# A change to a kernel

A Trainium2 kernel in raw Bass. Each change is traced through the code before it is run; then its result is given, and at the end why.

## The inputs

The reference program's inputs, by name, type and shape:

~~~text
x: float32 [16, 128, 256]
ctx_1024: float32 [16, 128, 256]
L0_attn_Wq: float32 [256, 1024]
L0_attn_Wk: float32 [256, 1024]
L0_attn_Wv: float32 [256, 1024]
L0_attn_Wg: float32 [256, 1024]
L0_attn_Wo: float32 [1024, 256]
L0_xattn_W: float32 [256, 256]
L0_ffn_gate_w: float32 [8, 256]
L0_ffn_down_w: float32 [8, 64, 256]
L0_ffn_down_b: float32 [8, 64]
L0_ffn_up_w: float32 [8, 256, 64]
L0_ffn_up_b: float32 [8, 256]
~~~

## The kernel

This version passes the check below. Parts that the changes do not touch are left out, as marked.

~~~python
from contextlib import ExitStack
import numpy as np
import concourse.bass as bass
from concourse import mybir
P = 128
F32 = mybir.dt.float32
F32R = mybir.dt.float32r
U32 = mybir.dt.uint32
ALU = mybir.AluOpType
ACT = mybir.ActivationFunctionType
AX = mybir.AxisListType.X
LN_EPS = 1e-5
NORM_EPS = 1e-12
TOPW_EPS = 1e-8
LEVELS = 7
BLOCK = 32
OUTER = LEVELS - 1
INNER = 5
KEEPS = 6
def shape_constants(sequences):
    ident = np.eye(P, dtype=np.float32)
    s = np.arange(P)[:, None] % BLOCK
    t = np.arange(BLOCK)[None, :]
    owned = [s == t] + [((s >> (l + 1)) == (t >> (l + 1))) & ((s >> l) % 2 == 0) & ((t >> l) % 2 == 1)
                        for l in range(INNER)]
    owned = np.stack([np.tile(m, (1, sequences)) for m in owned], axis=1).astype(np.float32)
    lanes = np.stack([np.arange(P) % (P // 2), np.arange(P)], axis=1).astype(np.float32)
    return ident, owned, lanes
def decoder_kernel(nc, x, ctx, ctxT, wq, wk, wv, wg, wo, xwT, gateT, expert, up_b,
                   ident_c, owned_c, lanes_c, out):
    B, T, D = x.shape
    H = wq.shape[1] // P
    KC = D // P
    GB = 4
    NG = B // GB
    N = GB * T
    U = NG * H
    E = gateT.shape[1]
    BN = expert.shape[0] // E
    TOP_K = 2
    assert T == P and D == 256 and N == 512 and E == 8 and TOP_K * BN == P and H == 8
    with ExitStack() as stack:
        def sb(name, shape, dt=F32):
            return stack.enter_context(nc.sbuf_tensor(name, shape, dt))
        def bank(name):
            return stack.enter_context(nc.psum_tensor(name, [P, 512], F32))
        def sem(name):
            return stack.enter_context(nc.semaphore(name))
        HI, LO = 0, 1
# ... lines 50 to 52 left out
        xw_sb = sb("xw_sb", [P, KC, D])
        gate_sb = sb("gate_sb", [P, KC, E])
        upb_sb = sb("upb_sb", [P, D])
        ident = sb("ident", [P, P])
        N_IN = GB * BLOCK
        owned = sb("owned", [P, 1 + INNER, N_IN])
        lanes = sb("lanes", [P, 2])
        ones = sb("ones", [P, 1])
        scratch = sb("scratch", [P, 1])
        warm = sb("warm", [P, 1])
        neg_half = sb("neg_half", [P, 8])
        x_buf = sb("x_buf", [P, 2, GB, D])
        ctx_sb = sb("ctx_sb", [P, GB, D])
# ... lines 66 to 76 left out
        states = sb("states", [P, OUTER, 2, N])
# ... lines 78 to 86 left out
        rowsT = sb("rowsT", [P, KC, N])
# ... lines 88 to 90 left out
        hidden = probs
# ... lines 92 to 102 left out
        top_idx = sb("top_idx", [P, GB, 8], U32)
        row_idx = sb("row_idx", [P, GB], U32)
        top_sum = sb("top_sum", [P, GB])
        top_w = sb("top_w", [P, GB, TOP_K])
        weight_k = sb("weight_k", [P, GB, TOP_K])
        weight_e = sb("weight_e", [P, GB])
        weight_col = sb("weight_col", [P, GB])
        sel = sb("sel", [P, GB, 2 * D + 1])
        downT = sb("downT", [P, GB, KC, P])
        stage_k, stage_g, stage_q = (
            states[:, 2 * k:2 * k + 2].rearrange("p l a n -> p (l a n)") for k in range(3))
        stage_v = v_sb[:].rearrange("p r b h v -> p (r b h v)")
        staged = ((wk_sb, stage_k), (wg_sb, stage_g), (wq_sb, stage_q), (wv_sb, stage_v))
        lo_bank, hi_bank, acc0, acc1 = (bank(n) for n in ("lo_bank", "hi_bank", "acc0", "acc1"))
        accs = (acc0, acc1)
        ring = tuple(bank("ring%d" % k) for k in range(4))
        AT_NEAR, AT_FAR, AT_NORM = 2 * N_IN, 2 * N_IN + 2 * BLOCK, 2 * N_IN + 6 * BLOCK
        w_hi, w_split, xT_hi, xT_lo = sem("w_hi"), sem("w_split"), sem("xT_hi"), sem("xT_lo")
        wk_in, wg_in, wq_in, wv_in = (sem(n) for n in ("wk_in", "wg_in", "wq_in", "wv_in"))
        w_in, c_in, ctx_in, ctxT_in, out_free = (
            sem(n) for n in ("w_in", "c_in", "ctx_in", "ctxT_in", "out_free"))
        sel_in = (sem("sel_in0"), sem("sel_in1"))
        x_in = (sem("x_in0"), sem("x_in1"))
        ident_in, consts_set = sem("ident_in"), sem("consts_set")
        g_mm, q_mm, k_mm, v_mm, norm_mm, level_mm, o_mm, oT_mm, wo_mm, tail_mm = (
            sem(n) for n in ("g_mm", "q_mm", "k_mm", "v_mm", "norm_mm", "level_mm", "o_mm", "oT_mm", "wo_mm",
                             "tail_mm"))
        alpha_set, q_set, q_sq_set, k_set, k_sq_set, carry_set, near_out, attnT_set, oT_set = (
            sem(n) for n in ("alpha_set", "q_set", "q_sq_set", "k_set", "k_sq_set", "carry_set", "near_out",
                             "attnT_set", "oT_set"))
# ... lines 133 to 136 left out
        x2T_set, probs_set, probsT_set, x3T_set, keys_set, downT_set, gelu_set, gate_exp_set = (
            sem(n) for n in ("x2T_set", "probs_set", "probsT_set", "x3T_set", "keys_set", "downT_set", "gelu_set",
                             "gate_exp_set"))
# ... lines 140 to 142 left out
        small, idx_set, weight_e_set, up_set, out_set = (
            sem(n) for n in ("small", "idx_set", "weight_e_set", "up_set", "out_set"))
        half_mm, half_out, half_row, half_rstd = (
            (sem(n + "0"), sem(n + "1")) for n in ("half_mm", "half_out", "half_row", "half_rstd"))
        def tail_slot(n, place):
            i, h = divmod(n, H)
            t = i - 1
            found = []
            if place == "S" and h == 3 and t >= 0:
                found = [("scores", t, 0)]
            if place == "S" and h == 4 and t >= 0:
                found = [("cross", t, 0), ("cross", t, 1)]
            if place == "B" and h == 4 and t >= 0:
                found = [("x3T", t, 0), ("x3T", t, 1)]
            if place == "S" and h == 0 and i >= 2:
                found = [("hid", i - 2, 0)]
            if place == "A" and h == 2 and t >= 0:
                found = [("x2T", t, 0), ("x2T", t, 1)]
            if place == "A" and h == 3:
                found = [("probsT", t, 0)] if t >= 0 else []
                found += [("xT", i + 1, 0), ("xT", i + 1, 1)] if i + 1 < NG else []
            if place == "S" and h == 6 and t >= 0:
                found = [("gate", t, 0)]
            if place == "A" and h in (6, 7):
                found = [("keys", i, h - 6)]
            if place == "B" and h == 7 and t >= 0:
                found = [("downT", t, 0), ("downT", t, 1)]
            if place == "B" and h == 0 and i >= 2:
                found = [("up", i - 2, 0), ("up", i - 2, 1)]
            return found
        def fill_order():
            order = [("xT", 0, 0), ("xT", 0, 1), ("k", 0), ("g", 0), ("q", 0), ("k", 1)]
            for n in range(U + 1):
                order.extend(tail_slot(n, "S"))
                if n < U:
                    order.append(("v", n))
                if n + 1 < U:
                    order.extend([("g", n + 1), ("q", n + 1)])
                if n >= 2:
                    order.append(("oT", n - 2))
                if n + 2 < U:
                    order.append(("k", n + 2))
                if n < U:
                    order.extend(tail_slot(n, "A"))
                if n >= 1:
                    order.append(("o", n - 1))
                if n < U:
                    order.extend(tail_slot(n, "B"))
            order.append(("oT", U - 1))
            order.extend(tail_slot(U, "B"))
            order.extend((kind, NG - 1, z) for kind in ("gate", "downT") for z in range(2))
            return order
        ORDER = fill_order()
        FILL = {name: j for j, name in enumerate(ORDER)}
        TAIL = {}
        for name in ORDER:
            if len(name) == 3:
                TAIL[name] = len(TAIL) + 1
        def freed_by(name):
            kind, n = name[0], name[1]
            if len(name) == 2:
                return {"g": (alpha_set, n + 1), "q": (q_sq_set, n + 1), "k": (k_sq_set, n + 1), "v": (v_set, n + 1),
                        "o": (o_set, n + 1), "oT": (oT_set, n + 1)}[kind]
            pair = 2 * n + name[2] + 1
            return {"xT": (xT_lo, pair), "x2T": (x2T_set, pair), "scores": (probs_set, n + 1),
                    "probsT": (probsT_set, n + 1), "cross": (cross_set, pair), "x3T": (x3T_set, pair),
                    "gate": (logits_in, n + 1 + name[2]), "keys": (keys_set, pair), "downT": (downT_set, pair),
                    "hid": (gelu_set, n + 1), "up": (out_set, pair)}[kind]
        def ring_of(name):
            return ring[FILL[name] % 4]
        NORMS = [("x", 0)]
# ... lines 214 to 217 left out
        NORM_AT = {name: j for j, name in enumerate(NORMS)}
        (MM_WO, MM_X2T, MM_SCORES, MM_PT, MM_AV, MM_POOL, MM_X3T, MM_HID, MM_UP) = range(1, 10)
        (TO_X2T, TO_PROBS, TO_PT, TO_X3T, TO_GELU) = range(1, 6)
        (AT_MID, AT_STATS, AT_MEAN, AT_VAR, AT_XN, AT_MAX, AT_NEG_MAX, AT_RSUM,
         AT_SUM2, AT_STATS2, AT_MEAN2, AT_VAR2, AT_XN2) = range(1, 14)
        half_bank = ((acc0, lo_bank), (acc1, hi_bank))
        last_rows = x_buf[:, (NG - 1) % 2]
        def positive(engine, s, value):
            if value > 0:
                engine.wait_ge(s, value)
        def view(tensor, start, dims):
            whole = tensor[:]
            return bass.AP(whole.tensor, whole.offset + start, [list(whole.ap[0])] + dims)
        def state_at(n, l):
            if l == 0:
                return state0, (n % 2) * N, (2 + n % 3) * N
            return states, (l - 1) * 2 * N, (l - 1) * 2 * N + N
        def halves(n, l, w, decays):
            tensor, q, k = state_at(n, l)
            first, second = (q + w, k) if decays else (q, k + w)
            return view(tensor, first, [[second - first, 2], [2 * w, N // (2 * w)], [1, w]])
        RUNS = ((0, 2), (1, 3, 4), (5, 6))
        DONE = {l: j + 1 for j, l in enumerate(l for run in RUNS for l in run)}
        LO_KEPT = 4
        def span_at(l):
            return 0 if l < 2 else 2 * (N // 2 - N // 2 ** l)
        N_W, N_C = 16 * 4, 16 * 2
        block = stack.enter_context(nc.Block())
        @block.sync
        def _(sp):
            def load_x(i):
                sp.dma_start(x_buf[:, i % 2], x[GB * i:GB * i + GB].rearrange("b t d -> t b d")).then_inc(x_in[i % 2], 16)
            def load_ctxT(i):
                for c in range(KC):
                    sp.dma_start(ctxT_sb[:, c], ctxT[GB * i:GB * i + GB, P * c:P * c + P].rearrange("b p t -> p b t")
                                 ).then_inc(ctxT_in, 16)
            def load_ctx(i):
                sp.dma_start(ctx_sb[:], ctx[GB * i:GB * i + GB].rearrange("b t d -> t b d")).then_inc(ctx_in, 16)
            def store(t, z):
                sp.wait_ge(out_set, 2 * t + z + 1)
                b = GB * t + 2 * z
                rows = x_mid if t < NG - 1 else last_rows
                sp.dma_start(out[b:b + 2].rearrange("b t d -> t b d"), rows[:, 2 * z:2 * z + 2]).then_inc(out_free, 16)
            load_x(0)
            sp.dma_start(ident[:], ident_c).then_inc(ident_in, 16)
            for dst, src, s in ((stage_k, wk, wk_in), (stage_g, wg, wg_in), (stage_q, wq, wq_in),
                                (stage_v, wv, wv_in)):
                sp.dma_start(dst.rearrange("p (c n) -> p c n", c=KC),
                             src.rearrange("(c p) n -> p c n", p=P)).then_inc(s, 16)
            for dst, src in ((owned, owned_c), (lanes, lanes_c)):
                sp.dma_start(dst[:], src).then_inc(c_in, 16)
            sp.dma_start(wo_sb[:], wo.rearrange("(h p) n -> p h n", p=P)).then_inc(w_in, 16)
            load_x(1)
            for dst, src in ((xw_sb, xwT), (gate_sb, gateT)):
                sp.dma_start(dst[:], src.rearrange("(c p) n -> p c n", p=P)).then_inc(w_in, 16)
            sp.dma_start(upb_sb[:], up_b).then_inc(w_in, 16)
            load_ctxT(0)
            load_ctx(0)
            for i in range(1, NG):
                sp.wait_ge(tail_mm, TAIL["keys", i - 1, 1])
                load_ctxT(i)
                if i >= 2:
                    store(i - 2, 0)
                    store(i - 2, 1)
                if i + 1 < NG:
                    sp.wait_ge(mid_set, 2 * i)
                    load_x(i + 1)
                sp.wait_ge(tail_mm, TAIL["cross", i - 1, 1])
                load_ctx(i)
            for t in (NG - 2, NG - 1):
                store(t, 0)
                store(t, 1)
            sp.wait_ge(out_free, 16 * 2 * NG)
        @block.gpsimd
        def _(pool):
            nc.gpsimd.memset(neg_half[:], -0.5)
            nc.gpsimd.memset(ones[:], 1.0)
            nc.gpsimd.memset(blocks[:], 0.0)
            nc.gpsimd.memset(attnT[:], 0.0).then_inc(consts_set, 1)
            pool.wait_ge(consts_set, 1)
            def ln_power(name):
                at = NORM_AT[name]
                pool.wait_ge(ln_var, at + 1)
                nc.gpsimd.tensor_tensor(rstd[:], var_eps[:], neg_half[:, 0:GB], ALU.pow).then_inc(ln_rstd, 1)
            def reciprocal_norms(m):
                pool.wait_ge(norm_sq_set, m + 3)
                positive(pool, o_set, m - 2)
                positive(pool, v_set, m - 1)
                if m + 2 < U:
                    nc.gpsimd.tensor_tensor(rnorm[:, m % 4, GB:2 * GB], norm_sq[:, GB:2 * GB],
                                            neg_half[:, GB:2 * GB], ALU.pow).then_inc(rk_set, 1)
                if m >= -1:
                    nc.gpsimd.tensor_tensor(rnorm[:, m % 4, 0:GB], norm_sq[:, 0:GB], neg_half[:, 0:GB],
                                            ALU.pow).then_inc(rq_set, 1)
            def fetch_experts(t, sequences, k=0):
                pool.wait_ge(idx_set, t + 1 + k)
                positive(pool, out_set, 2 * t)
                for b in sequences:
                    nc.gpsimd.indirect_dma_start(
                        sel[:, b], None, expert,
                        bass.IndirectOffsetOnAxis(ap=row_idx[:, b:b + 1], axis=0)).then_inc(sel_in[b // 2], 16)
            ln_power(("x", 0))
            reciprocal_norms(-2)
            reciprocal_norms(-1)
            for n in range(U):
                i, h = divmod(n, H)
                if h == 7 and i > 0:
                    pool.wait_ge(norm_mm, n + 2)
                    fetch_experts(i - 1, (1,))
                if 1 <= n:
                    reciprocal_norms(n - 1)
                if h == 2 and i > 0:
                    ln_power(("mid", i - 1))
                if h == 2 and i + 1 < NG:
                    ln_power(("x", i + 1))
                if h == 4 and i > 0:
                    ln_power(("cross", i - 1))
                if h == 6 and i > 0:
                    fetch_experts(i - 1, (0,))
                if h == 7 and i > 0:
                    for run, b in ((RUNS[0], 2), (RUNS[1], 3)):
                        pool.wait_ge(level_mm, LEVELS * n + DONE[run[-1]])
                        fetch_experts(i - 1, (b,))
            for z, step in ((0, 1), (1, 1), (0, 2), (1, 2)):
                pool.wait_ge(half_row[z], AT_VAR if step == 1 else AT_VAR2)
                nc.gpsimd.tensor_tensor(rstd[:, 2 * z:2 * z + 2], var_eps[:, 2 * z:2 * z + 2], neg_half[:, 0:2],
                                        ALU.pow).then_inc(half_rstd[z], 1)
            for z in range(2):
                fetch_experts(NG - 1, (2 * z, 2 * z + 1), z)
        @block.scalar
        def _(act):
            def alpha_out(n):
                act.wait_ge(g_mm, n + 1)
                positive(act, q0_set, n)
                positive(act, decayed, OUTER * (n - 1) + 1)
                nc.scalar.activation(alpha[:], ring_of(("g", n))[:], ACT.Sigmoid).then_inc(alpha_set, 1)
            def q_out(n):
                act.wait_ge(q_mm, n + 1)
# ... lines 356 to 369 left out
            def carry(n, l):
                if n > 0:
                    act.wait_ge(level_mm, LEVELS * (n - 1) + DONE[l])
                if l == 1:
                    act.wait_ge(q0_set, n + 1)
# ... lines 375 to 384 left out
            def expand_wide(n):
                act.wait_ge(level_mm, LEVELS * (n + 1))
                act.wait_ge(norm_mm, min(n + 3, U + 1))
                positive(act, o_mm, n)
# ... lines 389 to 405 left out
            def oT_out(n):
                act.wait_ge(oT_mm, n + 1)
                nc.scalar.copy(oT_sb[:, n % 2], ring_of(("oT", n))[:]).then_inc(oT_set, 1)
            def tail_to(dst, name, s):
                act.wait_ge(tail_mm, TAIL[name])
                nc.scalar.copy(dst, ring_of(name)[:]).then_inc(s, 1)
            def xT_upper(i):
                for c in range(KC):
                    tail_to(xnT[:, i % 2, HI, c], ("xT", i, c), xT_hi)
# ... lines 415 to 421 left out
            def gate_exp_out(t, of=slice(0, GB), k=0):
                act.wait_ge(logits_set, t + 1 + k)
                nc.scalar.activation(gate_exp[:, of], logits[:, of], ACT.Exp).then_inc(gate_exp_set, 1)
            def downT_out(t, z):
                tail_to(downT[:, 2 * z:2 * z + 2].rearrange("p b c n -> p (b c n)"), ("downT", t, z), downT_set)
# ... lines 427 to 459 left out
            def split_weights(k):
                act.wait_ge((wk_in, wg_in, wq_in, wv_in)[k], 16)
                parts, whole = staged[k]
                nc.scalar.copy(parts[:, HI].rearrange("p c n -> p (c n)"), whole).then_inc(w_hi, 1)
# ... lines 464 to 505 left out
            def half_rows(z, step):
                act.wait_ge(half_mm[z], MM_X2T if step == TO_X2T else MM_X3T)
                nc.scalar.copy(rowsT[:, :, 2 * T * z:2 * T * z + 2 * T],
                               half_bank[z][1][:].rearrange("p (c n) -> p c n", c=KC)).then_inc(half_out[z], 1)
            def half_probs(z):
                act.wait_ge(half_row[z], AT_NEG_MAX)
                for m in range(2):
                    b = 2 * z + m
                    last = nc.scalar.activation(probs[:, b], half_bank[z][0][:, T * m:T * m + T], ACT.Exp,
                                                bias=neg_max[:, b:b + 1], accum_out=prob_sum[:, b:b + 1])
                last.then_inc(half_out[z], 1)
            def half_probsT(z):
                act.wait_ge(half_mm[z], MM_PT)
                nc.scalar.copy(probsT[:, 2 * z:2 * z + 2],
                               half_bank[z][1][:, 0:2 * T].rearrange("p (b t) -> p b t", b=2)).then_inc(half_out[z], 1)
            def half_gelu(z):
                act.wait_ge(half_mm[z], MM_HID)
                for m in range(2):
                    b = 2 * z + m
                    last = nc.scalar.activation(hidden[:, b], half_bank[z][1][:, T * m:T * m + T], ACT.Gelu,
                                                bias=sel[:, b, 2 * D:2 * D + 1])
                last.then_inc(half_out[z], 1)
            t = NG - 1
            half_rows(0, TO_X2T)
            half_rows(1, TO_X2T)
            act.wait_ge(tail_mm, TAIL["up", t - 1, 1])
            half_probs(0)
            half_probsT(0)
            half_probs(1)
            half_probsT(1)
            for z in range(2):
                half_rows(z, TO_X3T)
                gate_exp_out(t, slice(2 * z, 2 * z + 2), z)
            nc.scalar.activation(warm[:], neg_half[:, 0:1], ACT.Gelu)
            downT_out(t, 0)
            half_gelu(0)
            downT_out(t, 1)
            half_gelu(1)
        @block.vector
        def _(dve):
            def wait_first(s, value):
                dve.wait_ge(s, value)
                nc.vector.memset(scratch[:], 0.0)
            def ln_variance(name, src):
# ... lines 550 to 558 left out
                dve.wait_ge(ln_stat, 2 * at + 2)
                nc.vector.tensor_scalar(var_eps[:], mean_var[:, :, 1], LN_EPS, None, ALU.add).then_inc(ln_var, 1)
            def ln_normalize(name, src, read):
                dve.wait_ge(ln_rstd, NORM_AT[name] + 1)
                if read is not None:
                    dve.wait_ge(tail_mm, TAIL[read])
                for b in range(GB):
                    last = nc.vector.tensor_scalar(xn[:, b], src[:, b], mean_var[:, b, 0:1], rstd[:, b:b + 1],
                                                   ALU.subtract, ALU.mult)
                last.then_inc(ln_out, 1)
            def decay(n, l):
                if n > 0:
                    dve.wait_ge(level_mm, LEVELS * (n - 1) + DONE[l])
                if l == 1:
                    dve.wait_ge(q0_set, n + 1)
# ... lines 574 to 578 left out
                if l < OUTER:
                    w = 2 ** (l - 1)
                    src, dst = (halves(n, m, w, True) for m in (l - 1, l))
                    by = view(alpha if l == 1 else spans, span_at(l - 1), [[1, 2], [2, N // (2 * w)], [0, w]])
                    nc.vector.tensor_tensor(dst, src, by, ALU.mult).then_inc(decayed, 1)
                else:
                    for operand, at, span in ((0, T - BLOCK, 2), (1, 0, 1)):
# ... lines 586 to 599 left out
            KEPT = ((lo_bank, 0, 0), (lo_bank, 1, 1), (lo_bank, 2, 3), (lo_bank, 3, 5), (hi_bank, 0, 2), (hi_bank, 1, 4))
# ... lines 601 to 657 left out
            def probs_rsum(t):
                dve.wait_ge(probs_set, t + 1)
                nc.vector.reciprocal(prob_rsum[:], prob_sum[:]).then_inc(rsum_set, 1)
            def cross_residual(t):
                dve.wait_ge(rsum_set, t + 1)
                for z in range(2):
                    dve.wait_ge(tail_mm, TAIL["cross", t, z])
                    src = ring_of(("cross", t, z))
                    for m in range(2):
# ... lines 667 to 671 left out
            def xT_lower(i):
                for c in range(KC):
                    dve.wait_ge(xT_hi, KC * i + c + 1)
                    nc.vector.tensor_tensor(xnT[:, i % 2, LO, c], ring_of(("xT", i, c))[:],
                                            xnT[:, i % 2, HI, c].bitcast(F32), ALU.subtract).then_inc(xT_lo, 1)
            def pool_rows(t):
                dve.wait_ge(x3T_set, KC * (t + 1))
                nc.vector.tensor_reduce(pooled[:], rowsT[:].rearrange("p c (b t) -> p c b t", b=GB), AX,
                                        ALU.add).then_inc(pooled_set, 1)
            def gate_products(t, of=slice(0, GB)):
                count = of.stop - of.start
                positive(dve, logits_in, t)
                nc.vector.tensor_tensor(gated[:, :, of], pooled[:, :, of].unsqueeze(3).broadcast_to([P, KC, count, E]),
                                        gate_sb[:].unsqueeze(2).broadcast_to([P, KC, count, E]),
                                        ALU.mult).then_inc(gated_set, 1)
            def gate_logits(t, of=slice(0, GB), k=0):
                count = of.stop - of.start
                dve.wait_ge(tail_mm, TAIL["gate", t, k])
                nc.vector.tensor_scalar(logits[:, of].rearrange("p b e -> p (b e)"),
                                        ring_of(("gate", t, k))[:, 0:count * E], 1.0 / T, None,
                                        ALU.mult).then_inc(logits_in, 1)
                dve.wait_ge(logits_in, t + 1 + k)
                nc.vector.tensor_reduce(gate_max[:, of], logits[:, of], AX, ALU.max).then_inc(gate_max_set, 1)
                dve.wait_ge(gate_max_set, t + 1 + k)
                nc.vector.tensor_tensor(logits[:, of], logits[:, of],
                                        gate_max[:, of].unsqueeze(2).broadcast_to([P, count, E]),
                                        ALU.subtract).then_inc(logits_set, 1)
            steps = [0]
            def link(ins, plain=False):
                ins.then_inc(small, 1)
                steps[0] += 1
                (wait_first if plain else dve.wait_ge)(small, steps[0])
            def choose(t, of=slice(0, GB), k=0):
                count = of.stop - of.start
                dve.wait_ge(gate_exp_set, t + 1 + k)
                link(nc.vector.tensor_reduce(gate_sum[:, of], gate_exp[:, of], AX, ALU.add))
                link(nc.vector.reciprocal(gate_sum[:, of], gate_sum[:, of]))
                link(nc.vector.tensor_tensor(gate_exp[:, of], gate_exp[:, of],
                                             gate_sum[:, of].unsqueeze(2).broadcast_to([P, count, E]), ALU.mult), True)
                for b in range(of.start, of.stop):
                    ins = nc.vector.max(top_val[:, b], gate_exp[:, b])
                link(ins, True)
                for b in range(of.start, of.stop):
                    ins = nc.vector.max_index(top_idx[:, b], top_val[:, b], gate_exp[:, b])
                link(ins)
                for z in range(2):
                    positive(dve, sel_in[z], 16 * 2 * t)
                for j in range(TOP_K):
                    of_k = slice(BN * j, BN * j + BN)
                    ins = nc.vector.tensor_scalar(row_idx[of_k, of], top_idx[of_k, of, j], float(BN), lanes[of_k, 0:1],
                                                  ALU.mult, ALU.add)
                ins.then_inc(idx_set, 1)
            def choice_weights(t, of=slice(0, GB)):
                count = of.stop - of.start
                link(nc.vector.tensor_tensor(top_sum[:, of], top_val[:, of, 0], top_val[:, of, 1], ALU.add))
                link(nc.vector.tensor_scalar(top_sum[:, of], top_sum[:, of], TOPW_EPS, None, ALU.add))
                link(nc.vector.reciprocal(top_sum[:, of], top_sum[:, of]))
                nc.vector.tensor_scalar(weight_k[:, of], top_idx[:, of, 0:TOP_K], lanes[:, 1:2], None, ALU.is_equal)
                link(nc.vector.tensor_tensor(top_w[:, of], top_val[:, of, 0:TOP_K],
                                             top_sum[:, of].unsqueeze(2).broadcast_to([P, count, TOP_K]), ALU.mult))
                for j in range(TOP_K):
                    of_k = slice(BN * j, BN * j + BN)
                    nc.vector.tensor_copy(weight_col[of_k, of], top_w[of_k, of, j])
                link(nc.vector.tensor_tensor(weight_k[:, of], weight_k[:, of], top_w[:, of], ALU.mult))
                nc.vector.tensor_tensor(weight_e[:, of], weight_k[:, of, 0], weight_k[:, of, 1],
                                        ALU.add).then_inc(weight_e_set, 1)
            def weigh_up(t, of=slice(0, GB), k=0):
                for z in range(2):
                    if of.start <= 2 * z < of.stop:
                        dve.wait_ge(sel_in[z], 16 * 2 * (t + 1))
                dve.wait_ge(weight_e_set, t + 1 + k)
                up = sel[:, of, D:2 * D]
                nc.vector.tensor_tensor(up, up, weight_col[:, of].unsqueeze(2).broadcast_to([P, of.stop - of.start, D]),
                                        ALU.mult).then_inc(up_set, 1)
            def last_residual(t):
                for z in range(2):
                    dve.wait_ge(tail_mm, TAIL["up", t, z])
                    two = slice(2 * z, 2 * z + 2)
                    nc.vector.tensor_tensor(x_mid[:, two], ring_of(("up", t, z))[:].rearrange("p (b d) -> p b d", b=2),
                                            x_mid[:, two], ALU.add).then_inc(out_set, 1)
            def tail_part(n, place):
                i, h = divmod(n, H)
# ... lines 754 to 844 left out
            def done(ins, z):
                ins.then_inc(half_row[z], 1)
# ... lines 847 to 872 left out
            def half_xn(z, count):
                dve.wait_ge(half_rstd[z], count)
                for b in (2 * z, 2 * z + 1):
                    ins = nc.vector.tensor_scalar(xn[:, b], last_rows[:, b], mean_var[:, b, 0:1], rstd[:, b:b + 1],
                                                  ALU.subtract, ALU.mult)
                done(ins, z)
            def half_max(z):
                two = slice(2 * z, 2 * z + 2)
                dve.wait_ge(half_mm[z], MM_SCORES)
                scores = half_bank[z][0][:, 0:2 * T].rearrange("p (b t) -> p b t", b=2)
                done(nc.vector.tensor_reduce(row_max[:, two], scores, AX, ALU.max), z)
                dve.wait_ge(half_row[z], AT_MAX)
                done(nc.vector.tensor_scalar(neg_max[:, two], row_max[:, two], -1.0, None, ALU.mult), z)
            def half_rsum(z):
                two = slice(2 * z, 2 * z + 2)
                dve.wait_ge(half_out[z], TO_PROBS)
                done(nc.vector.reciprocal(prob_rsum[:, two], prob_sum[:, two]), z)
            def half_gate_products(z):
                dve.wait_ge(half_mm[z], MM_POOL)
                sums = half_bank[z][0][:, 0:2 * KC].rearrange("p (c b) -> p c b", c=KC)
                nc.vector.tensor_tensor(gated[:, :, 2 * z:2 * z + 2], sums.unsqueeze(3).broadcast_to([P, KC, 2, E]),
                                        gate_sb[:].unsqueeze(2).broadcast_to([P, KC, 2, E]),
                                        ALU.mult).then_inc(gated_set, 1)
            def half_last(z):
                dve.wait_ge(half_mm[z], MM_UP)
                two = slice(2 * z, 2 * z + 2)
                nc.vector.tensor_tensor(last_rows[:, two], half_bank[z][0][:].rearrange("p (b d) -> p b d", b=2),
                                        last_rows[:, two], ALU.add).then_inc(out_set, 1)
            t = NG - 1
            pair = (slice(0, 2), slice(2, 4))
# ... lines 903 to 916 left out
            half_xn(0, 2)
            half_variance(1, AT_SUM2)
            half_gate_products(0)
            half_xn(1, 2)
            gate_logits(t, pair[0], 0)
            half_gate_products(1)
            choose(t, pair[0], 0)
            gate_logits(t, pair[1], 1)
            choose(t, pair[1], 1)
            choice_weights(t, pair[0])
            choice_weights(t, pair[1])
            weigh_up(t, pair[0], 0)
            weigh_up(t, pair[1], 1)
            half_last(0)
            half_last(1)
        @block.tensor
        def _(pe):
            mm = nc.tensor.matmul
            PARTS = ((HI, HI), (HI, LO), (LO, HI))
            filled = [0]
            def fill(name):
                j = filled[0]
                assert ORDER[j] == name
                filled[0] += 1
                if j >= 4:
                    s, value = freed_by(ORDER[j - 4])
                    pe.wait_ge(s, value)
                return ring[j % 4]
# ... lines 945 to 1073 left out
            def gate(t, of=slice(0, GB), k=0):
                dst = fill(("gate", t, k))
                pe.wait_ge(gated_set, t + 1 + k)
                count = of.stop - of.start
                for c in range(KC):
                    last = mm(dst[:, 0:count * E], ones[:].broadcast_to([P, P]),
                              gated[:, c, of].rearrange("p b e -> p (b e)"), start=(c == 0), stop=(c == KC - 1))
                return last
# ... lines 1082 to 1088 left out
            def down_transposed(t, z):
                dst = fill(("downT", t, z))
                pe.wait_ge(sel_in[z], 16 * 2 * (t + 1))
                for m in range(2):
                    for c in range(KC):
                        to = (KC * m + c) * P
                        last = nc.tensor.transpose(dst[:, to:to + P], sel[:, 2 * z + m, P * c:P * c + P], ident[:])
                return last
# ... lines 1097 to 1182 left out
            def half_transposed(z, step):
                pe.wait_ge(half_row[z], AT_XN if step == MM_X2T else AT_XN2)
                for c in range(KC):
                    for m in range(2):
                        to = 2 * T * c + T * m
                        last = nc.tensor.transpose(half_bank[z][1][:, to:to + T], xn[:, 2 * z + m, P * c:P * c + P],
                                                   ident[:])
                last.then_inc(half_mm[z], 1)
            def half_scores(z):
                pe.wait_ge(half_out[z], TO_X2T)
                for m in range(2):
                    b = 2 * z + m
                    for c in range(KC):
                        last = mm(half_bank[z][0][:, T * m:T * m + T], rowsT[:, c, T * b:T * b + T], projT[:, c, b],
                                  start=(c == 0), stop=(c == KC - 1))
                last.then_inc(half_mm[z], 1)
            def half_probsT(z):
                pe.wait_ge(half_out[z], TO_PROBS)
                for m in range(2):
                    last = nc.tensor.transpose(half_bank[z][1][:, T * m:T * m + T], probs[:, 2 * z + m], ident[:])
                last.then_inc(half_mm[z], 1)
            def half_context(z):
                pe.wait_ge(half_out[z], TO_PT)
                for m in range(2):
                    b = 2 * z + m
                    last = mm(half_bank[z][0][:, D * m:D * m + D], probsT[:, b], ctx_sb[:, b], start=True, stop=True)
                last.then_inc(half_mm[z], 1)
            t = NG - 1
            pe.wait_ge(ctx_in, 16 * NG)
            pe.wait_ge(keys_set, KC * NG)
            half_transposed(0, MM_X2T)
            half_scores(0)
# ... lines 1215 to 1219 left out
            half_context(1)
            def half_pool(z):
                pe.wait_ge(half_row[z], AT_XN2)
                for c in range(KC):
                    for m in range(2):
                        to = 2 * c + m
                        last = mm(half_bank[z][0][:, to:to + 1], xn[:, 2 * z + m, P * c:P * c + P], ones[:],
                                  start=True, stop=True)
                last.then_inc(half_mm[z], 1)
            half_pool(0)
            half_transposed(0, MM_X3T)
            gate(t, slice(0, 2), 0).then_inc(tail_mm, 1)
            half_pool(1)
            half_transposed(1, MM_X3T)
            gate(t, slice(2, 4), 1).then_inc(tail_mm, 1)
            def half_bias(z):
                pe.wait_ge(weight_e_set, t + 1 + z)
                pe.wait_ge(half_row[z], AT_SUM2)
                for m in range(2):
                    b = 2 * z + m
                    mm(half_bank[z][0][:, D * m:D * m + D], weight_e[:, b:b + 1].broadcast_to([P, P]), upb_sb[:],
                       start=(m == 0), stop=False)
            def half_hidden(z):
                pe.wait_ge(downT_set, 2 * t + 1 + z)
                pe.wait_ge(half_out[z], TO_X3T)
                for m in range(2):
                    b = 2 * z + m
                    for c in range(KC):
                        last = mm(half_bank[z][1][:, T * m:T * m + T], downT[:, b, c], rowsT[:, c, T * b:T * b + T],
                                  start=(c == 0), stop=(c == KC - 1))
                last.then_inc(half_mm[z], 1)
            def half_up(z):
                pe.wait_ge(half_out[z], TO_GELU)
                pe.wait_ge(up_set, t + 1 + z)
                for m in range(2):
                    b = 2 * z + m
                    last = mm(half_bank[z][0][:, D * m:D * m + D], hidden[:, b], sel[:, b, D:2 * D],
                              start=False, stop=(m == 1))
                last.then_inc(half_mm[z], 1)
            down_transposed(t, 0).then_inc(tail_mm, 1)
            half_hidden(0)
            half_bias(0)
            half_bias(1)
            half_up(0)
            down_transposed(t, 1).then_inc(tail_mm, 1)
            half_hidden(1)
            half_up(1)
def kernel(x, ctx_1024, L0_attn_Wq, L0_attn_Wk, L0_attn_Wv, L0_attn_Wg, L0_attn_Wo, L0_xattn_W,
           L0_ffn_gate_w, L0_ffn_down_w, L0_ffn_down_b, L0_ffn_up_w, L0_ffn_up_b):
    import concourse.bacc as bacc
    from concourse.bass_utils import run_bass_kernel_spmd
    E, BN, D = L0_ffn_down_w.shape
    ident, owned, lanes = shape_constants(4)
    expert = np.concatenate([L0_ffn_down_w, np.transpose(L0_ffn_up_w, (0, 2, 1)),
                             np.expand_dims(L0_ffn_down_b, 2)], axis=2)
    arrays = {
        "x": x,
        "ctx": ctx_1024,
        "ctxT": np.transpose(ctx_1024, (0, 2, 1)),
        "wq": L0_attn_Wq, "wk": L0_attn_Wk, "wv": L0_attn_Wv, "wg": L0_attn_Wg, "wo": L0_attn_Wo,
        "xwT": np.transpose(L0_xattn_W),
        "gateT": np.transpose(L0_ffn_gate_w),
        "expert": np.reshape(expert, (E * BN, 2 * D + 1)),
        "up_b": np.pad(L0_ffn_up_b, ((0, P - E), (0, 0))),
        "ident_c": ident, "owned_c": owned, "lanes_c": lanes,
    }
    arrays = {name + "_dram": np.ascontiguousarray(a) for name, a in arrays.items()}
    nc = bacc.Bacc("TRN2", target_bir_lowering=False, num_devices=1)
    args = [nc.dram_tensor(name, a.shape, mybir.dt.from_np(a.dtype), kind="ExternalInput").ap()
            for name, a in arrays.items()]
    out = nc.dram_tensor("out_dram", x.shape, F32, kind="ExternalOutput").ap()
    decoder_kernel(nc, *args, out)
    r = run_bass_kernel_spmd(nc, [arrays], core_ids=[0])
    return r.results[0]["out_dram"]
~~~

## The check

Each version is built for the chip and then run in the instruction-level simulator with its race detector on. The run must end, and the outputs must be finite and agree with the reference within bounds. A version can fail by a data race, a semaphore race, a deadlock, NaN or inf, wrong values, a read of memory that it has not written, or a refusal by the build. The simulator fills memory that was never written with NaN and refuses most reads of bytes that still belong to an earlier tile.

## Change 1, to the kernel above

~~~diff
--- before.py
+++ after.py
@@ -24,9 +24,10 @@
     owned = [s == t] + [((s >> (l + 1)) == (t >> (l + 1))) & ((s >> l) % 2 == 0) & ((t >> l) % 2 == 1)
                         for l in range(INNER)]
     owned = np.stack([np.tile(m, (1, sequences)) for m in owned], axis=1).astype(np.float32)
-    lanes = np.stack([np.arange(P) % (P // 2), np.arange(P)], axis=1).astype(np.float32)
+    lanes = np.stack([np.arange(P) % (P // 2), np.arange(P)] + [2 * j + np.arange(P) // (P // 2) for j in range(4)],
+                     axis=1).astype(np.float32)
     return ident, owned, lanes
-def decoder_kernel(nc, x, ctx, ctxT, wq, wk, wv, wg, wo, xwT, gateT, expert, up_b,
+def decoder_kernel(nc, x, ctx, ctxT, wq, wk, wv, wg, wo, xwT, gateT, expert, up_b, down_all, up_all, bias_all,
                    ident_c, owned_c, lanes_c, out):
     B, T, D = x.shape
     H = wq.shape[1] // P
@@ -56,7 +57,7 @@
         ident = sb("ident", [P, P])
         N_IN = GB * BLOCK
         owned = sb("owned", [P, 1 + INNER, N_IN])
-        lanes = sb("lanes", [P, 2])
+        lanes = sb("lanes", [P, 6])
         ones = sb("ones", [P, 1])
         scratch = sb("scratch", [P, 1])
         warm = sb("warm", [P, 1])
@@ -107,10 +108,18 @@
         weight_k = sb("weight_k", [P, GB, TOP_K])
         weight_e = sb("weight_e", [P, GB])
         weight_col = sb("weight_col", [P, GB])
+        UNITS = E * BN // P
+        dense_bias = sb("dense_bias", [P, UNITS])
+        top_f = sb("top_f", [P, GB, TOP_K])
+        chosen_k = sb("chosen_k", [P, GB, TOP_K, UNITS])
+        unit_w = sb("unit_w", [P, GB, UNITS])
         sel = sb("sel", [P, GB, 2 * D + 1])
         downT = sb("downT", [P, GB, KC, P])
         stage_k, stage_g, stage_q = (
             states[:, 2 * k:2 * k + 2].rearrange("p l a n -> p (l a n)") for k in range(3))
+        dense_down = states[:, 0].rearrange("p a n -> p (a n)").rearrange("p (c u) -> p c u", c=KC)
+        dense_up = states[:, 1].rearrange("p a n -> p (a n)").rearrange("p (j d) -> p j d", j=UNITS)
+        dense_hidden = states[:, 2:4].rearrange("p l a n -> p (l a) n")
         stage_v = v_sb[:].rearrange("p r b h v -> p (r b h v)")
         staged = ((wk_sb, stage_k), (wg_sb, stage_g), (wq_sb, stage_q), (wv_sb, stage_v))
         lo_bank, hi_bank, acc0, acc1 = (bank(n) for n in ("lo_bank", "hi_bank", "acc0", "acc1"))
@@ -123,6 +132,7 @@
             sem(n) for n in ("w_in", "c_in", "ctx_in", "ctxT_in", "out_free"))
         sel_in = (sem("sel_in0"), sem("sel_in1"))
         x_in = (sem("x_in0"), sem("x_in1"))
+        dense_in, unit_w_set = sem("dense_in"), sem("unit_w_set")
         ident_in, consts_set = sem("ident_in"), sem("consts_set")
         g_mm, q_mm, k_mm, v_mm, norm_mm, level_mm, o_mm, oT_mm, wo_mm, tail_mm = (
             sem(n) for n in ("g_mm", "q_mm", "k_mm", "v_mm", "norm_mm", "level_mm", "o_mm", "oT_mm", "wo_mm",
@@ -190,13 +200,13 @@
                     order.extend(tail_slot(n, "B"))
             order.append(("oT", U - 1))
             order.extend(tail_slot(U, "B"))
-            order.extend((kind, NG - 1, z) for kind in ("gate", "downT") for z in range(2))
+            order.extend((kind, NG - 1, z) for z in range(2) for kind in ("gate", "dense"))
             return order
         ORDER = fill_order()
         FILL = {name: j for j, name in enumerate(ORDER)}
         TAIL = {}
         for name in ORDER:
-            if len(name) == 3:
+            if len(name) == 3 and name[0] != "dense":
                 TAIL[name] = len(TAIL) + 1
         def freed_by(name):
             kind, n = name[0], name[1]
@@ -241,7 +251,7 @@
         LO_KEPT = 4
         def span_at(l):
             return 0 if l < 2 else 2 * (N // 2 - N // 2 ** l)
-        N_W, N_C = 16 * 4, 16 * 2
+        N_W, N_C = 16 * 4, 16 * 3
         block = stack.enter_context(nc.Block())
         @block.sync
         def _(sp):
@@ -264,7 +274,7 @@
                                 (stage_v, wv, wv_in)):
                 sp.dma_start(dst.rearrange("p (c n) -> p c n", c=KC),
                              src.rearrange("(c p) n -> p c n", p=P)).then_inc(s, 16)
-            for dst, src in ((owned, owned_c), (lanes, lanes_c)):
+            for dst, src in ((owned, owned_c), (lanes, lanes_c), (dense_bias, bias_all)):
                 sp.dma_start(dst[:], src).then_inc(c_in, 16)
             sp.dma_start(wo_sb[:], wo.rearrange("(h p) n -> p h n", p=P)).then_inc(w_in, 16)
             load_x(1)
@@ -284,6 +294,9 @@
                     load_x(i + 1)
                 sp.wait_ge(tail_mm, TAIL["cross", i - 1, 1])
                 load_ctx(i)
+            sp.wait_ge(level_mm, LEVELS * U)
+            sp.dma_start(dense_down, down_all.rearrange("(c p) u -> p c u", p=P)).then_inc(dense_in, 16)
+            sp.dma_start(dense_up, up_all.rearrange("(j p) d -> p j d", p=P)).then_inc(dense_in, 16)
             for t in (NG - 2, NG - 1):
                 store(t, 0)
                 store(t, 1)
@@ -309,8 +322,8 @@
                 if m >= -1:
                     nc.gpsimd.tensor_tensor(rnorm[:, m % 4, 0:GB], norm_sq[:, 0:GB], neg_half[:, 0:GB],
                                             ALU.pow).then_inc(rq_set, 1)
-            def fetch_experts(t, sequences, k=0):
-                pool.wait_ge(idx_set, t + 1 + k)
+            def fetch_experts(t, sequences):
+                pool.wait_ge(idx_set, t + 1)
                 positive(pool, out_set, 2 * t)
                 for b in sequences:
                     nc.gpsimd.indirect_dma_start(
@@ -342,8 +355,6 @@
                 pool.wait_ge(half_row[z], AT_VAR if step == 1 else AT_VAR2)
                 nc.gpsimd.tensor_tensor(rstd[:, 2 * z:2 * z + 2], var_eps[:, 2 * z:2 * z + 2], neg_half[:, 0:2],
                                         ALU.pow).then_inc(half_rstd[z], 1)
-            for z in range(2):
-                fetch_experts(NG - 1, (2 * z, 2 * z + 1), z)
         @block.scalar
         def _(act):
             def alpha_out(n):
@@ -520,10 +531,11 @@
                                half_bank[z][1][:, 0:2 * T].rearrange("p (b t) -> p b t", b=2)).then_inc(half_out[z], 1)
             def half_gelu(z):
                 act.wait_ge(half_mm[z], MM_HID)
-                for m in range(2):
-                    b = 2 * z + m
-                    last = nc.scalar.activation(hidden[:, b], half_bank[z][1][:, T * m:T * m + T], ACT.Gelu,
-                                                bias=sel[:, b, 2 * D:2 * D + 1])
+                for j in range(UNITS):
+                    src = half_bank[z][1] if j < 2 else ring_of(("dense", NG - 1, z))
+                    at = 2 * T * (j % 2)
+                    last = nc.scalar.activation(dense_hidden[:, j, 2 * T * z:2 * T * z + 2 * T], src[:, at:at + 2 * T],
+                                                ACT.Gelu, bias=dense_bias[:, j:j + 1])
                 last.then_inc(half_out[z], 1)
             t = NG - 1
             half_rows(0, TO_X2T)
@@ -537,9 +549,8 @@
                 half_rows(z, TO_X3T)
                 gate_exp_out(t, slice(2 * z, 2 * z + 2), z)
             nc.scalar.activation(warm[:], neg_half[:, 0:1], ACT.Gelu)
-            downT_out(t, 0)
+            act.wait_ge(c_in, N_C)
             half_gelu(0)
-            downT_out(t, 1)
             half_gelu(1)
         @block.vector
         def _(dve):
@@ -701,7 +712,7 @@
                 ins.then_inc(small, 1)
                 steps[0] += 1
                 (wait_first if plain else dve.wait_ge)(small, steps[0])
-            def choose(t, of=slice(0, GB), k=0):
+            def choose(t, of=slice(0, GB), k=0, rows=True):
                 count = of.stop - of.start
                 dve.wait_ge(gate_exp_set, t + 1 + k)
                 link(nc.vector.tensor_reduce(gate_sum[:, of], gate_exp[:, of], AX, ALU.add))
@@ -714,6 +725,8 @@
                 for b in range(of.start, of.stop):
                     ins = nc.vector.max_index(top_idx[:, b], top_val[:, b], gate_exp[:, b])
                 link(ins)
+                if not rows:
+                    return
                 for z in range(2):
                     positive(dve, sel_in[z], 16 * 2 * t)
                 for j in range(TOP_K):
@@ -735,13 +748,30 @@
                 link(nc.vector.tensor_tensor(weight_k[:, of], weight_k[:, of], top_w[:, of], ALU.mult))
                 nc.vector.tensor_tensor(weight_e[:, of], weight_k[:, of, 0], weight_k[:, of, 1],
                                         ALU.add).then_inc(weight_e_set, 1)
-            def weigh_up(t, of=slice(0, GB), k=0):
+            def unit_weights(of):
+                count = of.stop - of.start
+                shape = [P, count, TOP_K, UNITS]
+                link(nc.vector.tensor_copy(top_f[:, of], top_idx[:, of, 0:TOP_K]))
+                link(nc.vector.tensor_tensor(chosen_k[:, of], top_f[:, of].unsqueeze(3).broadcast_to(shape),
+                                             lanes[:, 2:2 + UNITS].unsqueeze(1).unsqueeze(1).broadcast_to(shape),
+                                             ALU.is_equal))
+                link(nc.vector.tensor_tensor(chosen_k[:, of], chosen_k[:, of],
+                                             top_w[:, of].unsqueeze(3).broadcast_to(shape), ALU.mult))
+                nc.vector.tensor_tensor(unit_w[:, of], chosen_k[:, of, 0], chosen_k[:, of, 1],
+                                        ALU.add).then_inc(unit_w_set, 1)
+            def weigh_hidden(z):
+                dve.wait_ge(half_out[z], TO_GELU)
+                dve.wait_ge(unit_w_set, z + 1)
+                for b in (2 * z, 2 * z + 1):
+                    units = dense_hidden[:, :, T * b:T * b + T]
+                    nc.vector.tensor_tensor(units, units, unit_w[:, b].unsqueeze(2).broadcast_to([P, UNITS, T]),
+                                            ALU.mult).then_inc(up_set, 1)
+            def weigh_up(t):
                 for z in range(2):
-                    if of.start <= 2 * z < of.stop:
-                        dve.wait_ge(sel_in[z], 16 * 2 * (t + 1))
-                dve.wait_ge(weight_e_set, t + 1 + k)
-                up = sel[:, of, D:2 * D]
-                nc.vector.tensor_tensor(up, up, weight_col[:, of].unsqueeze(2).broadcast_to([P, of.stop - of.start, D]),
+                    dve.wait_ge(sel_in[z], 16 * 2 * (t + 1))
+                dve.wait_ge(weight_e_set, t + 1)
+                up = sel[:, :, D:2 * D]
+                nc.vector.tensor_tensor(up, up, weight_col[:].unsqueeze(2).broadcast_to([P, GB, D]),
                                         ALU.mult).then_inc(up_set, 1)
             def last_residual(t):
                 for z in range(2):
@@ -920,13 +950,15 @@
             half_xn(1, 2)
             gate_logits(t, pair[0], 0)
             half_gate_products(1)
-            choose(t, pair[0], 0)
+            choose(t, pair[0], 0, rows=False)
+            choice_weights(t, pair[0])
+            unit_weights(pair[0])
             gate_logits(t, pair[1], 1)
-            choose(t, pair[1], 1)
-            choice_weights(t, pair[0])
+            choose(t, pair[1], 1, rows=False)
             choice_weights(t, pair[1])
-            weigh_up(t, pair[0], 0)
-            weigh_up(t, pair[1], 1)
+            unit_weights(pair[1])
+            weigh_hidden(0)
+            weigh_hidden(1)
             half_last(0)
             half_last(1)
         @block.tensor
@@ -1226,12 +1258,6 @@
                         last = mm(half_bank[z][0][:, to:to + 1], xn[:, 2 * z + m, P * c:P * c + P], ones[:],
                                   start=True, stop=True)
                 last.then_inc(half_mm[z], 1)
-            half_pool(0)
-            half_transposed(0, MM_X3T)
-            gate(t, slice(0, 2), 0).then_inc(tail_mm, 1)
-            half_pool(1)
-            half_transposed(1, MM_X3T)
-            gate(t, slice(2, 4), 1).then_inc(tail_mm, 1)
             def half_bias(z):
                 pe.wait_ge(weight_e_set, t + 1 + z)
                 pe.wait_ge(half_row[z], AT_SUM2)
@@ -1239,30 +1265,41 @@
                     b = 2 * z + m
                     mm(half_bank[z][0][:, D * m:D * m + D], weight_e[:, b:b + 1].broadcast_to([P, P]), upb_sb[:],
                        start=(m == 0), stop=False)
-            def half_hidden(z):
-                pe.wait_ge(downT_set, 2 * t + 1 + z)
-                pe.wait_ge(half_out[z], TO_X3T)
+            def half_hidden(z, js):
+                if js[0] == 0:
+                    pe.wait_ge(half_out[z], TO_X3T)
+                    pe.wait_ge(dense_in, 16 * 2)
+                    bank = half_bank[z][1]
+                else:
+                    bank = fill(("dense", t, z))
+                for j in js:
+                    to = 2 * T * (j % 2)
+                    for c in range(KC):
+                        last = mm(bank[:, to:to + 2 * T], dense_down[:, c, P * j:P * j + P],
+                                  rowsT[:, c, 2 * T * z:2 * T * z + 2 * T], start=(c == 0), stop=(c == KC - 1))
+                if js[-1] == UNITS - 1:
+                    last.then_inc(half_mm[z], 1)
+            def half_up(z):
                 for m in range(2):
                     b = 2 * z + m
-                    for c in range(KC):
-                        last = mm(half_bank[z][1][:, T * m:T * m + T], downT[:, b, c], rowsT[:, c, T * b:T * b + T],
-                                  start=(c == 0), stop=(c == KC - 1))
+                    pe.wait_ge(up_set, NG - 1 + b + 1)
+                    for j in range(UNITS):
+                        last = mm(half_bank[z][0][:, D * m:D * m + D], dense_hidden[:, j, T * b:T * b + T], dense_up[:, j],
+                                  start=False, stop=(m == 1 and j == UNITS - 1))
                 last.then_inc(half_mm[z], 1)
-            def half_up(z):
-                pe.wait_ge(half_out[z], TO_GELU)
-                pe.wait_ge(up_set, t + 1 + z)
-                for m in range(2):
-                    b = 2 * z + m
-                    last = mm(half_bank[z][0][:, D * m:D * m + D], hidden[:, b], sel[:, b, D:2 * D],
-                              start=False, stop=(m == 1))
-                last.then_inc(half_mm[z], 1)
-            down_transposed(t, 0).then_inc(tail_mm, 1)
-            half_hidden(0)
+            half_pool(0)
+            half_transposed(0, MM_X3T)
+            gate(t, slice(0, 2), 0).then_inc(tail_mm, 1)
+            half_hidden(0, (0, 1))
+            half_pool(1)
+            half_transposed(1, MM_X3T)
+            half_hidden(0, (2, 3))
+            gate(t, slice(2, 4), 1).then_inc(tail_mm, 1)
+            half_hidden(1, (0, 1))
+            half_hidden(1, (2, 3))
             half_bias(0)
             half_bias(1)
             half_up(0)
-            down_transposed(t, 1).then_inc(tail_mm, 1)
-            half_hidden(1)
             half_up(1)
 def kernel(x, ctx_1024, L0_attn_Wq, L0_attn_Wk, L0_attn_Wv, L0_attn_Wg, L0_attn_Wo, L0_xattn_W,
            L0_ffn_gate_w, L0_ffn_down_w, L0_ffn_down_b, L0_ffn_up_w, L0_ffn_up_b):
@@ -1272,6 +1309,7 @@
     ident, owned, lanes = shape_constants(4)
     expert = np.concatenate([L0_ffn_down_w, np.transpose(L0_ffn_up_w, (0, 2, 1)),
                              np.expand_dims(L0_ffn_down_b, 2)], axis=2)
+    units = np.reshape(L0_ffn_down_w, (E * BN, D))
     arrays = {
         "x": x,
         "ctx": ctx_1024,
@@ -1281,6 +1319,9 @@
         "gateT": np.transpose(L0_ffn_gate_w),
         "expert": np.reshape(expert, (E * BN, 2 * D + 1)),
         "up_b": np.pad(L0_ffn_up_b, ((0, P - E), (0, 0))),
+        "down_all": np.transpose(units),
+        "up_all": np.reshape(np.transpose(L0_ffn_up_w, (0, 2, 1)), (E * BN, D)),
+        "bias_all": np.transpose(np.reshape(L0_ffn_down_b, (E * BN // P, P))),
         "ident_c": ident, "owned_c": owned, "lanes_c": lanes,
     }
     arrays = {name + "_dram": np.ascontiguousarray(a) for name, a in arrays.items()}
~~~

### Trace

1. Hunks in order.
- `lanes` gains four columns `2*j + p//64`; its tile becomes [P, 6].
- The signature gains `down_all, up_all, bias_all`.
- New tiles: `dense_bias`, `top_f`, `chosen_k`, `unit_w`. Views of `states`: `dense_down` (layer 0), `dense_up` (layer 1), `dense_hidden` (layers 2, 3).
- Semaphores `dense_in`, `unit_w_set`.
- The ORDER tail becomes gate0, dense0, gate1, dense1; dense has no TAIL number.
- `N_C` 32 to 48, with a third `c_in` DMA.
- SP waits `level_mm` and issues two loads before the last stores.
- Pool loses the last fetch.
- ACT `half_gelu` runs over four units, two from lo/hi bank and two from the ring; `downT_out(t, z)` goes.
- DVE: `rows=False`, `unit_weights`, `weigh_hidden`; `weigh_up` loses its slices.
- PE: `half_hidden(z, js)`, a new `half_up`, a new issue order.
- Host: three arrays.

2. Shapes. E*BN = 512, so UNITS = 4. `states[:, 0]` holds 2*512 = 1024 floats: `dense_down` is [P,2,512]. `dense_up` is [P,4,256] = 1024. `dense_hidden` is [P,4,512] over layers 2 and 3. `down_all` is [256,512], `up_all` [512,256], `bias_all` [128,4]; each matches its destination. Unit 128j+p belongs to expert 2j + p//64, which is the lanes formula. The dict order after `up_b` is down_all, up_all, bias_all, ident_c, equal to the signature. Tile growth is 16+16+32+128+64 = 256 bytes per partition, small.

3. Do the DMAs overwrite `states` while it is in use? SP waits `level_mm >= LEVELS * U`, the count after all seven levels of the last unit. The `decayed` and carry results exist to feed those level products. The bodies of `levels`, `carry` and part of `decay` are left out, so their exact waits are not visible. The Trainium skill's TensorE page says matmuls complete in program order, so the final count covers PE's earlier reads. ACT's write to `dense_hidden` comes after `half_mm[z] >= 8`, later on the same PE stream. No printed line touches `states` afterwards under another name.

4. Can SP's new wait stall the stores that others need? It stands after the loop. At i = NG-1 the loop has already stored NG-3. The remaining stores are NG-2 (from `x_mid`) and NG-1 (from `last_rows`). No printed line makes level work depend on the NG-2 store. `dense_in` reaches 32 only with both loads complete, and PE asks for the full 32, so the partial-count hazard of the skill's DMA page does not arise.

5. Ring. The end of ORDER is hid, oT(U-2), o(U-1), oT(U-1), up0, up1, gate0, dense0, gate1, dense1. Four back: gate0 waits on o(U-1), dense0 on oT(U-1) (`oT_set` U), gate1 on up0 (`out_set` 2(NG-2)+1), dense1 on up1 (+2). `freed_by` is never asked for "dense", since only four entries remain. PE's fills run gate0, `half_hidden(0,(2,3))`, gate1, `half_hidden(1,(2,3))`; the assert holds. The four tail fills occupy four different banks. TAIL for gate0 and gate1 is consecutive, and PE increments `tail_mm` once for each, so skipping dense is consistent.

6. Half banks. `half_hidden(0,(0,1))` writes lo_bank at columns 0 and 256 after `half_out[0] >= 4`, when ACT's x3T copy has left that bank. Does the start at j=1 damage j=0? It clears bits over the bank, not data, as the skill's PSUM page states, and j=0 has finished its two-step group. z=1 does the same in hi_bank. `half_mm[z]` goes pool 6, x3T 7, hid 8, up 9: one increment from js (2,3), none from (0,1). ACT's wait at 8 covers lo_bank/hi_bank and the ring bank together. While ACT reads z=0, PE writes hi_bank, dense1 and acc, all other banks.

7. Cycle check.
- PE's `half_hidden(0,(0,1))` needs ACT's `half_rows(0, TO_X3T)`, which needs MM_X3T issued just before.
- ACT's `gate_exp_out` for pair 0 needs gate0, already issued. PE's gate1 needs `half_gate_products(1)`, which stands before `choose` on DVE and needs pool 1, issued earlier.
- `half_rows(1, TO_X3T)` follows gate_exp 0; PE's `half_hidden(1,(0,1))` waits for it after gate1.
- DVE's pair 1 follows from gate1 and gate_exp 1, and PE's hidden work asks for no DVE output beyond `out_set`.
- Gelu, weigh_hidden and half_up then form a chain with no return edge.

8. DVE dependencies. `choose(..., rows=False)` returns after `link(ins)` on max_index, so `top_idx` is complete. The skipped `sel_in` waits guarded `row_idx`, no longer written here. `choice_weights` links `top_w`. In `unit_weights`, the U32-to-float copy, the comparison and the product are each linked; the sum increments `unit_w_set`, awaited at z+1. Both broadcasts reach [P,2,2,4]: three free dimensions, as in `gated`. Operands are SBUF fp32, apart from the converting copy's source. The comparison is on small exact integers. `weight_e` pair 1 writes columns apart from those PE reads for pair 0.

9. Counts on `up_set`. NG-1 earlier tails give one increment each, assuming the hidden `tail_part` still calls `weigh_up(t)`. Then one per sequence: PE waits NG-1+b+1 for b = 0..3. At b=0 the four units of columns 0..127 are weighted. DVE's work at b=1 uses columns 128..255 and ACT's z=1 writes 256..511, so no bytes are shared. The wait on `half_out[z] >= 5` moved to DVE and reaches PE through `up_set`.

10. Accumulators. `half_bias(z)` starts with m=0; m=1 without start overwrites cleared bits, and `half_up` adds four units on each half. DVE's read of pooled sums in acc precedes its `weight_e_set` increment, which `half_bias` waits for. The value is bias plus the sum over all 512 units of weight*gelu*up, with weight zero for unchosen experts: the same mathematics as the gathered form.

11. Removed blocks. Without the last fetch, nothing waits for `idx_set` or `sel_in` at t = NG-1. PE's last down_transposed and ACT's two downT copies went together. `dense_bias` is guarded by `act.wait_ge(c_in, N_C)` at 48, matching three DMAs.

12. Weighing: no fault follows from the printed lines. The riskiest access is the DMA into `states[:, 0:2]`, closed by `sp.wait_ge(level_mm, LEVELS * U)`; what remains uncertain is the omitted bodies. The forecast is a pass.

Verdict before the run: it passes the check (chance of passing: 86 in 100).

### Result

The version passed the check. It also gave the right result on a Trainium2 chip.

## Why change 1 passed

A near version deadlocked:

~~~text
DeadlockException: Deadlock detected!
simulate(): machine quiescent with 20 timeline(s) still parked — deadlock:
  core 0 I-104: parked on SemWait { wait: SyncWait { sync_type: semaphore, id: 175, ant_name: Some("out_set"), wait_mode: sem_ge_imm, wait_value: Some(7), wait_reg: None }, receive_overhead_ns: 0 }
  core 0 I-12628: parked on SemWait { wait: SyncWait { sync_type: semaphore, id: 173, ant_name: Some("weight_e_set"), wait_mode: sem_ge_imm, wait_value: Some(5), wait_reg: None }, receive_overhead_ns: 12 }
[cut]
~~~

From that version to this one:

~~~diff
--- before.py
+++ after.py
@@ -207,5 +207,5 @@
         TAIL = {}
         for name in ORDER:
-            if len(name) == 3:
+            if len(name) == 3 and name[0] != "dense":
                 TAIL[name] = len(TAIL) + 1
         def freed_by(name):
~~~

The place that could most easily have broken is the numbering of `tail_mm`. ORDER now ends gate0, dense0, gate1, dense1, and DVE's `gate_logits` waits for `TAIL["gate", t, k]`. PE does `.then_inc(tail_mm, 1)` after each gate but not after `fill(("dense", t, z))`; the dense products signal through `half_mm[z]`. `len(name) == 3 and name[0] != "dense"` keeps the numbers equal to the increments.

The near version lacks the second condition. dense0 then takes a number, so gate1's number is one above the last value `tail_mm` reaches. gate0's number is unchanged, so pair 0 gets through its gate and its weights, though not to `half_last(0)`. Pair 1 stops in `gate_logits(t, pair[1], 1)`; this wait is likely among the lines cut from the message.

The two printed waits fit. `store(t, 0)` asks `out_set` for 2t+1 = 7, so t = NG-1 = 3 and NG = 4. `half_bias(1)` asks `weight_e_set` for t+1+1 = 5. Pair 0 brings it to 4, which lets `half_bias(0)` pass, and pair 1's `choice_weights` is never reached. `half_last(0)`, which would give the seventh `out_set`, stands behind it on DVE.

The deciding rule comes from the code: each number in TAIL must be matched by one increment of `tail_mm`, in order.

The trace in hindsight. Step 5 decided it: it found gate0 and gate1 consecutive in TAIL, with PE incrementing `tail_mm` once for each, "so skipping dense is consistent". That is the condition the near version drops. 

The last step named the DMA into `states` as the riskiest access, while the near run concerns the numbering; the trace had closed that too. Step 3 rested on the left-out bodies of `levels`, `carry` and `decay`, and step 9 assumed that the left-out `tail_part` still calls `weigh_up(t)`. The simulator pass settles both doubts for the checker: no race at the loads, and `up_set` reaches 4 to 7 as awaited. On the chip, one correct result is known.

To carry over. When a change adds names to a list from which wait values are numbered, count the increments the engine really makes for each name. A name that signals through another semaphore must stay out of the numbering, or every later wait is one too high.
